# SBUF placement of the window loop's row-sum and nonzero-flag tiles, relative to the buffers of the key/value phase

A Trainium2 kernel in raw Bass, reviewed for correctness before it was run.

## The reference

~~~python
import numpy as np
import jax
import jax.numpy as jnp
def _softmax(x, axis=-1):
    return jax.nn.softmax(x, axis=axis)
def _gelu(x):
    return jax.nn.gelu(x, approximate=True)
def _silu(x):
    return jax.nn.silu(x)
def _sigmoid(x):
    return jax.nn.sigmoid(x)
def _layernorm(x, axis=-1, eps=1e-05):
    m = jnp.mean(x, axis=axis, keepdims=True)
    v = jnp.var(x, axis=axis, keepdims=True)
    return (x - m) / jnp.sqrt(v + eps)
def _scatter_add(tgt, idx, src, axis=0):
    return tgt.at[idx].add(src)
def _segment_sum(src, seg, n):
    return jax.ops.segment_sum(src, seg, n)
kernel_name = 'mk_cond_seq_d1_seqx_r2_7ccbf2'
def setup_inputs(seed: int=0):
    np.random.seed(seed)
    _w = jnp.asarray
    def _rec_inputs():
        import jax
        import jax.numpy as jnp
        _rk = jax.random.key(seed)
        x = 1.648e-05 + 1 * jax.random.normal(jax.random.fold_in(_rk, 1), (128, 128, 512), jnp.float32)
        _lenS = 128 - jax.random.randint(jax.random.fold_in(_rk, 7), (128,), 0, max(1, 128 // 4) + 1, jnp.int32)
        _lenS2 = 128 - jax.random.randint(jax.random.fold_in(_rk, 8), (128,), 0, max(1, 128 // 4) + 1, jnp.int32)
        cond_1024 = 0.00191187 + 0.999416 * jax.random.normal(jax.random.fold_in(_rk, 11), (128, 512), jnp.float32)
        _validS = jnp.arange(128)[None, :] < _lenS[:, None]
        _validS2 = jnp.arange(128)[None, :] < _lenS2[:, None]
        _causal = jnp.tril(jnp.ones((128, 128), dtype=bool))
        mask_BxSxSx11_ik0 = jnp.where(jnp.ones((128, 128, 128, 11), dtype=bool), 0, 1).astype(jnp.int32)
        return (x, cond_1024, mask_BxSxSx11_ik0)
    x, cond_1024, mask_BxSxSx11_ik0 = _rec_inputs()
    def _L0_cond_setup():
        import jax, jax.numpy as jnp
        import numpy as np
        NONGT = 20
        H = 16
        NEG = -9000000000000000.0
        def _gat_attention(self_feat, cond_adj, label_bias, Wq, bq, Wk, bk, Wout, bout):
            B, N, F = self_feat.shape
            ng = min(NONGT, N)
            dh = F // H
            kv = self_feat[:, :ng]
            qh = (self_feat @ Wq.T + bq).reshape(B, N, H, dh)
            kh = (kv @ Wk.T + bk).reshape(B, ng, H, dh)
            aff = jnp.einsum('bnhd,bmhd->bnhm', qh, kh) * (1.0 / np.sqrt(dh))
            mask = cond_adj[:, :, None, :] > 0
            aff = jnp.where(mask, aff, NEG) + label_bias[:, :, None, :]
            w = jax.nn.softmax(aff, axis=-1)
            out_t = jnp.einsum('bnhm,bmf->bnhf', w, kv)
            out = jnp.einsum('bnhf,hgf->bnhg', out_t, Wout) + bout.reshape(H, F // H)
            return out.reshape(B, N, F)
        def _forward(v, q, adj, W_self, b_self, w_bias, b_bias, Wq, bq, Wk, bk, Wout, bout):
            adj_f = adj.astype(jnp.float32)
            exp_v = v
            row_zero = exp_v.sum(-1) == 0
            q_exp = jnp.where(row_zero[..., None], 0.0, q[:, None, :])
            vcq = jnp.concatenate([exp_v, q_exp], axis=-1)
            self_feat = vcq @ W_self.T + b_self
            output = self_feat
            for d in range(2):
                A = adj_f if d == 0 else jnp.swapaxes(adj_f, 1, 2)
                A = A[:, :, :NONGT, :]
                cond = A.sum(-1)
                vb = A @ w_bias + b_bias
                output = output + _gat_attention(self_feat, cond, vb, Wq[d], bq[d], Wk[d], bk[d], Wout[d], bout[d])
            rel = jax.nn.relu(output)
            return exp_v + rel
        key = jax.random.key(seed)
        ks = jax.random.split(key, 8)
        B, N, L, F, Q = (128, 36, 11, 512, 512)
        IN = F + Q
        s = 0.02
        return {'v': jax.random.normal(ks[0], (B, N, F), jnp.float32), 'q': jax.random.normal(ks[1], (B, Q), jnp.float32), 'adj': jax.random.randint(ks[2], (B, N, N, L), 0, 2, jnp.int32), 'W_self': jax.random.normal(ks[3], (F, IN), jnp.float32) * s, 'b_self': jnp.zeros((F,), jnp.float32), 'w_bias': jax.random.normal(ks[4], (L,), jnp.float32) * s, 'b_bias': jnp.zeros((), jnp.float32), 'Wq': jax.random.normal(ks[5], (2, F, F), jnp.float32) * s, 'bq': jnp.zeros((2, F), jnp.float32), 'Wk': jax.random.normal(ks[6], (2, F, F), jnp.float32) * s, 'bk': jnp.zeros((2, F), jnp.float32), 'Wout': jax.random.normal(ks[7], (2, H, F // H, F), jnp.float32) * s, 'bout': jnp.zeros((2, F), jnp.float32)}
    _L0_cond_all = _L0_cond_setup()
    _L0_cond_in = {k: v for k, v in _L0_cond_all.items() if k in ('W_self', 'b_self', 'w_bias', 'b_bias', 'Wq', 'bq', 'Wk', 'bk', 'Wout', 'bout')}
    del _L0_cond_all
    return {'x': x, 'cond_1024': cond_1024, 'mask_BxSxSx11_ik0': mask_BxSxSx11_ik0, 'L0_cond_W_self': _L0_cond_in['W_self'], 'L0_cond_b_self': _L0_cond_in['b_self'], 'L0_cond_w_bias': _L0_cond_in['w_bias'], 'L0_cond_b_bias': _L0_cond_in['b_bias'], 'L0_cond_Wq': _L0_cond_in['Wq'], 'L0_cond_bq': _L0_cond_in['bq'], 'L0_cond_Wk': _L0_cond_in['Wk'], 'L0_cond_bk': _L0_cond_in['bk'], 'L0_cond_Wout': _L0_cond_in['Wout'], 'L0_cond_bout': _L0_cond_in['bout']}
def reference(x, cond_1024, mask_BxSxSx11_ik0, L0_cond_W_self, L0_cond_b_self, L0_cond_w_bias, L0_cond_b_bias, L0_cond_Wq, L0_cond_bq, L0_cond_Wk, L0_cond_bk, L0_cond_Wout, L0_cond_bout):
    import jax
    import jax.numpy as jnp
    def _L0_cond_ref(v, q, adj, W_self, b_self, w_bias, b_bias, Wq, bq, Wk, bk, Wout, bout):
        import jax, jax.numpy as jnp
        import numpy as np
        NONGT = 20
        H = 16
        NEG = -9000000000000000.0
        def _gat_attention(self_feat, cond_adj, label_bias, Wq, bq, Wk, bk, Wout, bout):
            B, N, F = self_feat.shape
            ng = min(NONGT, N)
            dh = F // H
            kv = self_feat[:, :ng]
            qh = (self_feat @ Wq.T + bq).reshape(B, N, H, dh)
            kh = (kv @ Wk.T + bk).reshape(B, ng, H, dh)
            aff = jnp.einsum('bnhd,bmhd->bnhm', qh, kh) * (1.0 / np.sqrt(dh))
            mask = cond_adj[:, :, None, :] > 0
            aff = jnp.where(mask, aff, NEG) + label_bias[:, :, None, :]
            w = jax.nn.softmax(aff, axis=-1)
            out_t = jnp.einsum('bnhm,bmf->bnhf', w, kv)
            out = jnp.einsum('bnhf,hgf->bnhg', out_t, Wout) + bout.reshape(H, F // H)
            return out.reshape(B, N, F)
        def _forward(v, q, adj, W_self, b_self, w_bias, b_bias, Wq, bq, Wk, bk, Wout, bout):
            adj_f = adj.astype(jnp.float32)
            exp_v = v
            row_zero = exp_v.sum(-1) == 0
            q_exp = jnp.where(row_zero[..., None], 0.0, q[:, None, :])
            vcq = jnp.concatenate([exp_v, q_exp], axis=-1)
            self_feat = vcq @ W_self.T + b_self
            output = self_feat
            for d in range(2):
                A = adj_f if d == 0 else jnp.swapaxes(adj_f, 1, 2)
                A = A[:, :, :NONGT, :]
                cond = A.sum(-1)
                vb = A @ w_bias + b_bias
                output = output + _gat_attention(self_feat, cond, vb, Wq[d], bq[d], Wk[d], bk[d], Wout[d], bout[d])
            rel = jax.nn.relu(output)
            return exp_v + rel
        return _forward(v, q, adj, W_self, b_self, w_bias, b_bias, Wq, bq, Wk, bk, Wout, bout)
    x = _L0_cond_ref(x, cond_1024, mask_BxSxSx11_ik0, L0_cond_W_self, L0_cond_b_self, L0_cond_w_bias, L0_cond_b_bias, L0_cond_Wq, L0_cond_bq, L0_cond_Wk, L0_cond_bk, L0_cond_Wout, L0_cond_bout)
    return x
_drawn_inputs = setup_inputs
def setup_inputs(seed=0):
    import zlib
    import numpy as np
    out = dict(_drawn_inputs(seed))
    spreads = {'L0_cond_b_self': (0.0, 0.1),
     'L0_cond_bq': (0.0, 0.1),
     'L0_cond_bk': (0.0, 0.1),
     'L0_cond_bout': (0.0, 0.1)}
    factors = {}
    for name, (base, spread) in spreads.items():
        noise = np.random.default_rng([zlib.crc32(name.encode()), seed]).standard_normal(out[name].shape)
        drawn = base * np.exp(spread * noise) if base else spread * noise
        out[name] = jnp.asarray(drawn.astype(out[name].dtype))
    for name, factor in factors.items():
        out[name] = (out[name] * factor).astype(out[name].dtype)
    return out
~~~

## The kernel before

This version failed with a data race:

~~~text
RaceCondition: Single-core race (core 0)
WRITE(sums) without proper synchronization with prior op READ(kv_fl) which is PE instruction #1978, but this WRITE is only synchronized with PE instructions through #1952.
Prior Instruction I-8034 :  PE Matmult out=[dt.float32@low_banks_set:[[2048, 128], [1, 320]]] in=[dt.float32r@kv_fl_set+1280:[[2560, 128], [1, 320]], dt.float32r@wkv_h_set+256:[[8192, 128], [1, 128]]] start_tensor_calc=False stop_tensor_calc=False tile_size=(128, 128) tile_position=(0, 0) 
Current Instruction I-5471 : ACT Activation wait:S[xs_loaded]>=16 out=[dt.float32@xs_set:[[1024, 128], [1, 512]], dt.float32@sums_set:[[2, 128], [1, 1]]] in=[dt.float32@xs_set:[[1024, 128], [1, 512]], 0, 1, 0] func=ActivationFunctionType.Copy  update:S[summed]++1
~~~

Parts that the change does not touch are left out, as marked.

~~~python
from contextlib import ExitStack
import concourse.bass as bass
from concourse import mybir
ALU = mybir.AluOpType
ACT = mybir.ActivationFunctionType
AX = mybir.AxisListType
F32 = mybir.dt.float32
F32R = mybir.dt.float32r
BF16 = mybir.dt.bfloat16
I32 = mybir.dt.int32
P = 128
Q = 32
NQ = P // Q
H = 16
DIRS = 2
KEYS = 20
NEG = -9000000000000000.0
MASKED = float(NEG)
def chunk_columns(ap, j):
    return ap.rearrange("k (p j) -> k p j", j=NQ)[:, :, j]
def due(count):
    return not (isinstance(count, int) and count <= 0)
# ... lines 23 to 33 left out
HALF_LOADS = 2 * NQ
def load_half_rows(eng, v, n, par, sem):
    HB, MH = v["HB"], v["MH"]
# ... lines 37 to 43 left out
def build(nc, x, cond, adj, W_self, b_self, w_bias, b_bias, Wq, bq, Wk, bk, Wout, bout, out):
    B, N, F = x.shape
    NG = min(KEYS, N)
    L = adj.shape[3]
    C = F // P
    DH = F // H
    SCALE = 1.0 / float(DH) ** 0.5
    HC = P // DH
    KB = 32
    KBLOCKS = B // KB
    KT = KB * NG
    HB = KB // 2
    MH = NG // 2
    HALF = HB * NG
    WH = DIRS * NG
    NW = H * WH // P
    CB = 256
# ... lines 61 to 64 left out
    k_dram = nc.dram_tensor("k_dram", [DIRS * C, P, B, NG], F32, kind="Internal").ap()
    v_dram = nc.dram_tensor("v_dram", [H, DIRS, NG, B, DH], F32, kind="Internal").ap()
    z_dram = nc.dram_tensor("z_dram", [2, 2, DIRS * C, NQ, B * NG], F32, kind="Internal").ap()
    c_dram = nc.dram_tensor("c_dram", [B, F], F32, kind="Internal").ap()
    with ExitStack() as whole:
        def scope(stack):
            def sb(name, shape, dt):
                return stack.enter_context(nc.sbuf_tensor(name, shape, dt))
            def sem(name):
                return stack.enter_context(nc.semaphore(name))
            return sb, sem
        sb, sem = scope(whole)
        low_banks = whole.enter_context(nc.psum_tensor("low_banks", [P, NQ, 512], F32))
        bank = [low_banks[:, i, :] for i in range(NQ)]
        bank += [whole.enter_context(nc.psum_tensor(f"bank{i}", [P, 512], F32))[:] for i in range(NQ, 8)]
# ... lines 80 to 141 left out
def prepare_weights(nc, sb, sem, bank, v):
    B, F, C, CB, SCALE, HALF, MH = (v[n] for n in ("B", "F", "C", "CB", "SCALE", "HALF", "MH"))
# ... lines 144 to 146 left out
    R = F // P
    MATS = 2 * DIRS
# ... lines 149 to 199 left out
    RING = 6
# ... lines 201 to 205 left out
    WS_TURN = turns(C, lambda j: (ws_low, j + 1))
    WQ_TURN = turns(DIRS * C, lambda q: ((wq_even, wq_odd)[q % 2], q // 2 + 1))
    W2_TURN = turns(C, lambda j: ((w2_even, w2_odd)[j % 2], j // 2 + 1))
    COND_TURN, = turns(1, lambda i: (cond_out, 1))
    CT_TURN, = turns(1, lambda i: (ct_out, 1))
    CROW_TURN, = turns(1, lambda i: (crow_out, 1))
    M_TURN = [turns(C, lambda j, n=n: (wkv_low, C * n + j + 1)) for n in range(MATS)]
# ... lines 213 to 459 left out
SMALL_LOADS = 16 * 5
def keys_and_values(nc, sb, sem, bank, v):
    B, F, C, NG, KB, KBLOCKS, HB, MH, HALF, DH, SCALE = (v[n] for n in (
        "B", "F", "C", "NG", "KB", "KBLOCKS", "HB", "MH", "HALF", "DH", "SCALE"))
    ws_h, ws_l, wkv_h, wkv_l, cb, bk_s = (v[n] for n in ("ws_h", "ws_l", "wkv_h", "wkv_l", "cb", "bk_s"))
    HALVES = 2 * KBLOCKS
    NK = DIRS * C
    MQ = HALF // Q
    ZQ = Q // 2
# ... lines 469 to 510 left out
    RING = 6
    SUM_SLOT = 2
    FEAT_SLOT = (4, 6, 8, 10)
    PROJ_SLOT = tuple(s for s in range(5 + 2 * NK) if s != SUM_SLOT and s not in FEAT_SLOT)
    SLOTS = len(PROJ_SLOT) + len(FEAT_SLOT) + 1
# ... lines 516 to 689 left out
        def one_half(blk, n, par, first, last, tail):
            by_conditions(n, 0)
            by_conditions(n, 1)
            if not last:
                conditions(n + 1)
            for j in range(C):
                by_conditions(n, 2 + j)
                if not last:
                    feature_low(n + 1, 1 - par, j)
            by_conditions(n, 6)
            by_conditions(n, 7)
            if not tail:
                add_chunks(n + 2, par)
                x_lows(n + 2, par)
            elif not last:
                pool.wait_ge(pe_feat, C * HALVES)
                v["early_clear"](pool)
            constants_low(n)
        add_chunks(0, 0)
        conditions(0)
        for j in range(C):
            feature_low(0, 0, j)
        add_chunks(1, 1)
        pool.wait_ge(v["cq_out"], 2 * NK)
        halves(pool, one_half)
    def scalar_program(act):
        def feature_high(n, par, j):
            act.wait_ge(feat_out, C * n + j + 1)
            if due(2 * NK * (n - 1)):
                act.wait_ge(pe_kv, 2 * NK * (n - 1))
            nc.scalar.activation(fh[:, par, j, :], fs[:, j % 2, :], ACT.Copy).then_inc(f_high, 1)
        def x_cast(n, par, j):
            act.wait_ge(x_turned, C * n + j + 1)
            act.wait_ge(pe_feat, C * (n - 1))
            nc.scalar.activation(x_cols(xh, j, par), x_cols(xt, j, par), ACT.Copy).then_inc(x_high, 1)
        def key_out(n, par, p):
            act.wait_ge(pe_kv, 2 * NK * n + p + 1)
            if due(16 * (4 * n + p // 2)):
                act.wait_ge(k_stored[p % 2], 16 * (4 * n + p // 2))
            if due(NK * n + p - 1):
                act.wait_ge(by_condition, NK * n + p - 1)
                act.wait_ge(by_bias, NK * n + p - 1)
            nc.scalar.activation(kst[:, p % 2, :], slot_bank(par, PROJ_SLOT[p]), ACT.Identity, scale=SCALE,
                                 bias=bk_s[:, p:p + 1]).then_inc(kv_out, 1)
        def store_key(n, p):
            act.wait_ge(kv_out, 2 * NK * n + p + 1)
            act.dma_start(v["k_dram"][p, :, bass.ds(n * HB, HB), :],
                          kst[:, p % 2, :].rearrange("p (b m) -> p b m", m=NG)).then_inc(k_stored[p % 2], 16)
        def by_biases(n, p):
            if due(NK * n + p - 1):
                act.wait_ge(p_turned, NK * n + p - 1)
            nc.scalar.activation(prod[:, p % 2, 0, :], kst[:, p % 2, :], ACT.Copy,
                                 scale=bq_all[:, p:p + 1]).then_inc(by_bias, 1)
        def constants_high(n):
            act.wait_ge(z_summed, NK * (n + 1))
            if due(n):
                act.wait_ge(z_turned, n)
            nc.scalar.activation(zz[:, 0, :, :, 0:MQ], zs[:], ACT.Copy).then_inc(z_high, 1)
        def value_out(n, par, m):
            act.wait_ge(pe_kv, 2 * NK * n + NK + m + 1)
            if due(NK * n + m - 1):
                act.wait_ge(v_turned, NK * n + m - 1)
            src = slot_bank(par, PROJ_SLOT[NK + m]).rearrange("p (b m) -> p b m", m=NG)
            if m < C:
                nc.scalar.activation(vst[:, m % 2, :, 0:NG], src, ACT.Identity,
                                     bias=v["v_bias"][:, m:m + 1]).then_inc(kv_out, 1)
            else:
                nc.scalar.activation(vst[:, m % 2, :, 0:NG], src, ACT.Copy).then_inc(kv_out, 1)
        def one_half(blk, n, par, first, last, tail):
            for j in range(C):
                key_out(n, par, j)
                store_key(n, j)
                by_biases(n, j)
            for j in range(C):
                key_out(n, par, C + j)
                store_key(n, C + j)
                by_biases(n, C + j)
                if not last:
                    feature_high(n + 1, 1 - par, j)
            for m in range(NK):
                value_out(n, par, m)
                if m < C and not tail:
                    x_cast(n + 2, par, m)
                if m == (2 if last else 5):
                    constants_high(n)
            if tail and not last:
                v["early_sums"](act)
        for j in range(C):
            feature_high(0, 0, j)
        act.wait_ge(v["bk_done"], 1)
        act.wait_ge(v["cq_out"], 2 * NK)
        act.wait_ge(v["bias_done"], 2)
        act.wait_ge(pads_set, 2)
        halves(act, one_half)
    def tensor_program(pe):
        def free(n, par, slot, first, last):
            a = SLOTS * par + slot
            while True:
                a -= RING
                ago, s = divmod(a, SLOTS)
                m = n + (ago - par)
                projected = s in PROJ_SLOT
                if first and ago < par and projected:
                    if a < -SLOTS:
                        return
                    continue
                if last and ago == par and not projected:
                    continue
                break
            if projected:
                pe.wait_ge(kv_out, 2 * NK * m + PROJ_SLOT.index(s) + 1)
            elif s == SUM_SLOT:
                pe.wait_ge(nz_done, m + 2)
            else:
                pe.wait_ge(feat_out, C * (m + 1) + FEAT_SLOT.index(s) + 1)
        def three(dst, wh, wl, mh, ml):
            for j in range(C):
                for k, (a, b) in enumerate(((wh, mh), (wh, ml), (wl, mh))):
                    mm = nc.tensor.matmul(dst, a(j), b(j), start=(j == 0 and k == 0), stop=(j == C - 1 and k == 2))
            return mm
        def sums(n, par):
            pe.wait_ge(chunks_added, (C - 1) * (n + 1))
            nc.tensor.matmul(slot_bank(1 - par, SUM_SLOT), ones[:].bitcast(F32), chunk_sum[:],
                             start=True, stop=True).then_inc(pe_sum, 1)
        def features(n, par, jo):
            if jo == 0:
                pe.wait_ge(x_low, C * n + C)
            three(slot_bank(1 - par, FEAT_SLOT[jo]),
                  lambda j: ws_h[:, j, jo * P:jo * P + P], lambda j: ws_l[:, j, jo * P:jo * P + P],
                  lambda j: x_cols(xh, j, par), lambda j: x_cols(xl, j, par)).then_inc(pe_feat, 1)
        def projection(n, par, p):
            m, c = p // C, p % C
            three(slot_bank(par, PROJ_SLOT[p]),
                  lambda j: wkv_h[:, m, j, c * P:c * P + P], lambda j: wkv_l[:, m, j, c * P:c * P + P],
                  lambda j: fh[:, par, j, :], lambda j: fl[:, par, j, :]).then_inc(pe_kv, 1)
        def one_half(blk, n, par, first, last, tail):
            def project(p):
                free(n, par, PROJ_SLOT[p], first, last)
                projection(n, par, p)
            def next_sums():
                if not last:
                    free(n, par, SUM_SLOT, first, last)
                    sums(n + 1, 1 - par)
            def next_features(jo):
                if not last:
                    free(n, par, FEAT_SLOT[jo], first, last)
                    features(n + 1, 1 - par, jo)
            pe.wait_ge(f_low, C * (n + 1))
            project(0)
            project(1)
            next_sums()
            project(2)
            next_features(0)
            project(3)
            next_features(1)
            project(4)
            next_features(2)
            project(5)
            next_features(3)
            for p in range(6, 2 * NK):
                project(p)
        pe.wait_ge(v["wkv_low"], 2 * DIRS * C)
        sums(0, 0)
        features(0, 0, 0)
        features(0, 0, 1)
        pe.wait_ge(nz_done, 1)
        features(0, 0, 2)
        pe.wait_ge(feat_out, 1)
        features(0, 0, 3)
        halves(pe, one_half)
    return sync_program, vector_program, gpsimd_program, scalar_program, tensor_program
def window_loop(nc, sb, sem, bank, low_banks, v):
    B, N, F, C, NG, L, DH, WH, NW = (v[n] for n in ("B", "N", "F", "C", "NG", "L", "DH", "WH", "NW"))
    ws_h, ws_l, a_rows, key_tile = (v[n] for n in ("ws_h", "ws_l", "a_rows", "key_tile"))
    identity, identity_b = v["identity"], v["identity_b"]
    PAIRS = B // 2
    AGES = 4
    WIN = 2 * AGES
    HU = H // 2
    UN = HU * NG
    HM = H * NG
    NO = DIRS * C
    EDGE = 4
    EG = B // EDGE
    ZK = 4
    SLOTS = 4
    PARTS = ((0, 3), (3, 5))
    assert H * WH == NW * P and NW == 5 and AGES == 4 and N == P
    rows = sb("rows_main", [P, 2, 2 * N // Q, P], F32)
    xt = sb("xt_main", [P, C, WIN, N], F32)
    adj0 = sb("adj0", [P, EDGE * NG, L], I32)
    adj1 = sb("adj1", [EDGE * NG, N, L], I32)
    xs = sb("xs", [P, 2, F], F32)
    wb = sb("wb", [P, L], F32)
    bb = sb("bb", [P, 1], F32)
    vb = sb("vb", [P, N], F32)
    cn = sb("cn", [P, N], F32)
    m0s = sb("m0s", [P, EDGE, NG], F32)
    m1r = sb("m1r", [EDGE * NG, N], F32)
    nzm = sb("nzm", [P, AGES, P], BF16)
    xh = sb("xh_main", [P, C, 2, N], F32R)
    xl = sb("xl_main", [P, C, 2, N], F32R)
    flags = sb("flags", [P, AGES, N], F32R)
    masks = sb("masks", [P, DIRS, WIN, NG], F32)
    kx = sb("kx", [P, 2, NQ, 2 * C, WIN * NG], F32)
    zc = sb("zc", [P, AGES, 2, DIRS * HM], F32R)
    sc = sb("sc", [P, WIN, DIRS * HM], F32)
    wt = sb("wt", [P, 2, NW * P], F32)
    sums = sb("sums", [P, 2], F32)
    nzf = sb("nzf", [P, WIN], F32)
    mx = sb("mx", [P, 2, DIRS * H], F32)
    sm = sb("sm", [P, 2, DIRS * H], F32)
    rs = sb("rs", [P, 2, DIRS * H], F32)
    wtt = sb("wtt", [P, 2, NW, P], F32)
    vbd = sb("vbd", [P, 2, NW, SLOTS, 2 * DH], F32)
    xk = sb("xk", [P, 2, 2, F], F32)
    res = sb("res", [P, 2, 2, F], F32)
    rows_loaded = [sem("rows_loaded0"), sem("rows_loaded1")]
    key_loaded = [sem("key_loaded0"), sem("key_loaded1")]
    xs_loaded = sem("xs_loaded")
    xk_loaded = [sem("xk_loaded0"), sem("xk_loaded1")]
    vbd_loaded = [sem("vbd_loaded0"), sem("vbd_loaded1")]
    c_loaded = [sem("c_loaded0"), sem("c_loaded1")]
    out_stored = [sem("out_stored0"), sem("out_stored1")]
    adj_loaded = [sem("adj0_loaded"), sem("adj1_loaded")]
    edge_consts = sem("edge_consts")
    set_once = sem("set_once")
    cleared = sem("cleared")
    zc_cleared = sem("zc_cleared")
    x_turned = sem("x_turned")
    x_high = sem("x_high")
    x_low = sem("x_low")
    summed = sem("summed")
    nz_ready = sem("nz_ready")
    zc_loaded = [sem("zc_loaded0"), sem("zc_loaded1")]
    pe_e = sem("pe_e")
    e_out = sem("e_out")
    pe_gen = sem("pe_gen")
    gen_taken = sem("gen_taken")
    edge_sum = sem("edge_sum")
    weighed = sem("weighed")
    bias_sum = [sem("bias_sum0"), sem("bias_sum1")]
    masked = sem("masked")
    m_done = [sem("m0_done"), sem("m1_done")]
    pe_m1 = sem("pe_m1")
    mask_set = sem("mask_set")
    pe_s = sem("pe_s")
    s_added = sem("s_added")
    mx_ready = sem("mx_ready")
    s_shifted = sem("s_shifted")
    e_ready = sem("e_ready")
    sum_ready = sem("sum_ready")
    rs_ready = sem("rs_ready")
    wt_ready = sem("wt_ready")
    pe_ta = sem("pe_ta")
    pe_tb = sem("pe_tb")
    wtt_ready = sem("wtt_ready")
    c_scaled = sem("c_scaled")
    pe_self = sem("pe_self")
    pe_out = sem("pe_out")
    out_taken = sem("out_taken")
    clipped = sem("clipped")
    res_ready = sem("res_ready")
    OUT, TURN = bank[6], bank[7]
    MASK = low_banks[:, 0, 2 * UN:2 * UN + EDGE * NG]
    ROUNDS = ((0, 1, 2), (3, 4, 5), (6, 7))
    NR = len(ROUNDS)
    def closing(p):
        return isinstance(p.k, int) and p.n == PAIRS - 1
    def out_bank(p, b):
        return bank[5 - AGES * PAIRS % 2] if closing(p) and b == 0 else OUT
    class Pair:
        def __init__(self, k, c):
            self.k, self.c = k, c
            self.n = 4 * k + c
            self.half = 2 * k + c // 2
            self.par = c % 2
            self.ring = 2 * (c % AGES)
        def back(self, a):
            return Pair(self.k, self.c - a)
        def real(self):
            return not isinstance(self.k, int) or 0 <= self.n < PAIRS
    def ages(t):
        return [a for a in range(AGES - 1, -1, -1) if t.back(a).real()]
    def scored(t, a):
        if isinstance(t.k, int):
            earlier = sum(len(ages(Pair(0, u))) for u in range(t.n))
            return earlier + len([o for o in ages(t) if o >= a])
        return 4 * t.n - 2 - a
    def has_window(t):
        return not isinstance(t.k, int) or 0 <= t.n < PAIRS + AGES - 1
    def window(t):
        ws = [2 * (AGES - 1 - a) for a in ages(t)]
        return min(ws), max(ws) + 2
    def rounds(t):
        if isinstance(t.k, int):
            lo, hi = window(t)
            if hi - lo == 2:
                return (tuple(range(2 * C)),)
            if hi - lo < WIN:
                return (tuple(range(C)), tuple(range(C, 2 * C)))
        return ROUNDS
    def gone(t):
        if isinstance(t.k, int):
            return sum(len(rounds(Pair(u // 4, u % 4))) for u in range(min(t.n, PAIRS + AGES - 1)))
        return NR * t.n - 4
    def round_at(t, place):
        n = len(rounds(t))
        return {1: (0, None, None), 2: (0, None, 1), 3: (0, 1, 2)}[n][place]
    def generated(t, g):
        lo, hi = window(t)
        n, w = len(rounds(t)[g]), (hi - lo) * NG
        return low_banks[:, :, 0:n * w].rearrange("p r (u x) -> p r u x", u=n)
    def taken(t, g):
        lo, hi = window(t)
        r = rounds(t)[g]
        return kx[:, t.par, :, r[0]:r[-1] + 1, lo * NG:hi * NG]
    def unit(t):
        u = t.c % 4
        return u // 2, u % 2
    def edge_group(t):
        return (t.n + 2) // 2 if isinstance(t.k, int) else 2 * t.k + (t.c + 2) // 2
    def has_edges(g):
        return not isinstance(g, int) or 0 <= g < EG
    def slots(eng, body, first):
        for n in range(first, 4):
            body(Pair(n // 4, n % 4))
        with eng.Fori(1, PAIRS // 4 - 1) as k:
            for c in range(4):
                body(Pair(k, c))
        for n in range(PAIRS - 4, PAIRS + 4):
            body(Pair(n // 4, n % 4))
    def all_slots(body, first):
        for n in range(first, PAIRS + 4):
            body(Pair(n // 4, n % 4))
    def value_pieces():
        for c in range(NW):
            for s in range(SLOTS):
                h = 3 * c + s
                yield c, s, max(P * c, WH * h), min(P * c + P, WH * h + WH)
    PIECES = len(list(value_pieces()))
    def load_rows(sp, p):
        q = v["x"][bass.ds(2 * p.n, 2)].rearrange("b (t c) (i k) -> i c (b t) k", c=Q, k=P)
        for i in range(NQ):
            sp.dma_start(rows[Q * i:Q * i + Q, p.par], q[i]).then_inc(rows_loaded[p.par], 16)
    def load_sum_rows(sp, p):
        sp.dma_start(xs[:], v["x"][bass.ds(2 * p.n, 2)].rearrange("b n f -> n b f")).then_inc(xs_loaded, 16)
    def load_keys(sp, t):
        d, hh = unit(t)
        o = C * d + 2 * hh
        lo, hi = window(t)
        b0 = 2 * (t.n - AGES + 1) + lo
        sp.dma_start(key_tile[:, t.par, :, lo * NG:hi * NG],
                     v["k_dram"][o:o + 2, :, bass.ds(b0, hi - lo), :].rearrange("o p b m -> p o (b m)")
                     ).then_inc(key_loaded[t.par], 16)
    def load_edges(sp, g, d):
        a = v["adj"][bass.ds(EDGE * g, EDGE)]
        if d == 0:
            sp.dma_start(adj0[:].rearrange("p (b m) l -> p b (m l)", b=EDGE),
                         a[:, :, 0:NG, :].rearrange("b n m l -> n b (m l)")).then_inc(adj_loaded[0], 16)
        else:
            for b in range(EDGE):
                sp.dma_start(adj1[b * NG:b * NG + NG].rearrange("p n l -> p (n l)"),
                             a[b, 0:NG].rearrange("m n l -> m (n l)")).then_inc(adj_loaded[1], 16)
    def turn_pair(dve, p, chunks):
        for j in chunks:
            block_transpose(nc.vector, xt[:, j, p.ring:p.ring + 2, :].rearrange("p b n -> p (b n)"),
                            rows[:, p.par], j).then_inc(x_turned, 1)
    def early_loads(sp):
        load_rows(sp, Pair(0, 0))
        load_rows(sp, Pair(0, 1))
        load_keys(sp, Pair(0, 0))
        load_keys(sp, Pair(0, 1))
    def late_loads(sp):
        sp.dma_start(wb[:], v["w_bias"].partition_broadcast(P)).then_inc(edge_consts, 16)
        sp.dma_start(bb[:], v["b_bias"].partition_broadcast(P)).then_inc(edge_consts, 16)
        load_edges(sp, 0, 0)
        load_sum_rows(sp, Pair(0, 0))
        load_edges(sp, 0, 1)
    edges = (adj0, adj1)
    def nonzero_rows(dve, p):
        dve.wait_ge(summed, 2 * p.n + 2)
        if p.back(4).real():
            dve.wait_ge(c_scaled, 2 * (p.n - 4) + 2)
            dve.wait_ge(pe_e, p.n - 3)
        nc.vector.tensor_scalar(nzf[:, p.ring:p.ring + 2], sums[:], 0.0, None, ALU.not_equal).then_inc(nz_ready, 1)
        spread = nzm[:, p.c % AGES, 0:2 * ZK].rearrange("p (b z) -> p b z", z=ZK)
        nc.vector.tensor_scalar(spread[:, :, 2:ZK], sums[:].unsqueeze(2).to_broadcast([P, 2, 2]), 0.0, None,
                                ALU.not_equal).then_inc(nz_ready, 1)
    def shape_of(d):
        return edges[d].shape[0], edges[d].shape[1]
    def count_and_weigh(dve, g, d):
        R, X = shape_of(d)
        dve.wait_ge(adj_loaded[d], (16, 16 * EDGE)[d] * (g + 1))
        nc.vector.tensor_reduce(cn[0:R, 0:X], edges[d][:], AX.X, ALU.add).then_inc(edge_sum, 1)
        dve.wait_ge(edge_sum, 2 * g + d + 1)
        nc.vector.tensor_tensor(edges[d][:].bitcast(F32), edges[d][:],
                                wb[0:R, :].unsqueeze(1).to_broadcast([R, X, L]), ALU.mult).then_inc(weighed, 1)
    def total_and_mask(dve, g, d):
        R, X = shape_of(d)
        dve.wait_ge(weighed, 2 * g + d + 1)
        nc.vector.tensor_reduce(vb[0:R, 0:X], edges[d][:].bitcast(F32), AX.X, ALU.add).then_inc(bias_sum[d], 1)
        nc.vector.tensor_scalar(cn[0:R, 0:X], cn[0:R, 0:X], 0.0, MASKED, ALU.is_le, ALU.mult).then_inc(masked, 1)
        dve.wait_ge(bias_sum[d], g + 1)
        dve.wait_ge(masked, 2 * g + d + 1)
        if d == 0:
            if due(g):
                dve.wait_ge(mask_set, 2 * g)
            o = m0s[:].rearrange("p b m -> p (b m)")
        else:
# ... lines 1100 to 1117 left out
    def row_sums(act, p):
# ... lines 1119 to 1121 left out
        for b in range(2):
            nc.scalar.activation(xs[:, b, :], xs[:, b, :], ACT.Copy, accum_out=sums[:, b:b + 1]).then_inc(summed, 1)
    def early_sums(act):
        row_sums(act, Pair(0, 0))
# ... lines 1126 to 1332 left out
    def scalar_program(act):
# ... lines 1334 to 1339 left out
        def scale_condition(p, b):
            if b == 0:
                act.wait_ge(c_loaded[p.par], 16 * (p.half + 1))
            nc.scalar.activation(res[:, p.par, b, :], res[:, p.par, b, :], ACT.Copy,
                                 scale=nzf[:, p.ring + b:p.ring + b + 1]).then_inc(c_scaled, 1)
        def clip(p, b):
            act.wait_ge(out_taken, 2 * p.n + b + 1)
# ... lines 1347 to 1563 left out
_INS = ["x", "cond_1024", "mask_BxSxSx11_ik0", "L0_cond_W_self", "L0_cond_b_self", "L0_cond_w_bias",
        "L0_cond_b_bias", "L0_cond_Wq", "L0_cond_bq", "L0_cond_Wk", "L0_cond_bk", "L0_cond_Wout", "L0_cond_bout"]
def kernel(**inputs):
# ... lines 1567 to 1571 left out
    for name in _INS:
# ... lines 1573 to 1576 left out
        args.append(nc.dram_tensor(f"in_{name}", a.shape, mybir.dt.from_np(a.dtype), kind="ExternalInput").ap())
    args.append(nc.dram_tensor("out_0", inputs["x"].shape, F32, kind="ExternalOutput").ap())
# ... lines 1579 to 1582 left out
~~~

## The change

The window loop computes the first pair's row sums early, on the scalar engine, while the tensor engine still projects the last half of keys and values. The window loop's SBUF tiles reuse the addresses of the key/value phase, so everything touched early must sit where that phase has already finished. The change allocates `sums` and `nzf` right after `nzm`, at the end of the group of small early tiles. They then fall on the storage of the finished input and feature stage instead of on `kv_fl`.

~~~diff
--- before.py
+++ after.py
@@ -886,18 +886,18 @@
     cn = sb("cn", [P, N], F32)
     m0s = sb("m0s", [P, EDGE, NG], F32)
     m1r = sb("m1r", [EDGE * NG, N], F32)
     nzm = sb("nzm", [P, AGES, P], BF16)
+    sums = sb("sums", [P, 2], F32)
+    nzf = sb("nzf", [P, WIN], F32)
     xh = sb("xh_main", [P, C, 2, N], F32R)
     xl = sb("xl_main", [P, C, 2, N], F32R)
     flags = sb("flags", [P, AGES, N], F32R)
     masks = sb("masks", [P, DIRS, WIN, NG], F32)
     kx = sb("kx", [P, 2, NQ, 2 * C, WIN * NG], F32)
     zc = sb("zc", [P, AGES, 2, DIRS * HM], F32R)
     sc = sb("sc", [P, WIN, DIRS * HM], F32)
     wt = sb("wt", [P, 2, NW * P], F32)
-    sums = sb("sums", [P, 2], F32)
-    nzf = sb("nzf", [P, WIN], F32)
     mx = sb("mx", [P, 2, DIRS * H], F32)
     sm = sb("sm", [P, 2, DIRS * H], F32)
     rs = sb("rs", [P, 2, DIRS * H], F32)
     wtt = sb("wtt", [P, 2, NW, P], F32)
~~~

## The check

The check is the build for the chip, then a run in the instruction-level simulator with its race detector on. The run must end, and the outputs must be finite and agree with the reference within bounds. The ways it can end:

A. it passes
B. a data race: two accesses to the same memory (SBUF, PSUM or DRAM) that nothing orders, a PSUM bank conflict among them
C. a semaphore race: a wait that different increments can meet, or an increment or clear that is not ordered with a wait and can change what the wait sees
D. deadlock or hang: instructions wait on each other for ever, whether the build finds the cycle, the simulator stops, or the run times out
E. NaN or inf turns up in an output or on the way
F. wrong values: finite, but they differ from the reference by more than the check allows
G. a read of memory that was never written or still holds another tile's data, or an access out of bounds
H. the build refuses the kernel: no space, an operand or instruction that the hardware rules do not allow, or a check of the builder such as low-precision accumulation
I. the chip stops the program with an error

## The review, before the run

Only allocation order changes. No instruction, wait or increment moves, so the question is which old bytes the new addresses cover and who still uses them.

**Old place.** Per-partition sizes from the window base:
- `rows` 8192, `xt` 16384, `adj0` 3520, `adj1` 5632, `xs` 4096. `xs` ends at 37824.
- `wb`, `bb`, `vb`, `cn`, `m0s`, `m1r` and `nzm` end at about 40752 to 40832, depending on padding.
- `xh`, `xl`, `flags`, `masks`, `kx`, `zc`, `sc` and `wt` add 98560.

The old `sums` therefore lay near 139.3 KB, inside `kv_fl` at parity 1, chunk 0. The last half reads that chunk in every projection.

**What ACT has synchronised with.** `early_sums` runs when `tail and not last`, after the last `value_out` of half n = HALVES-2. That call waits `pe_kv >= 2 * NK * n + NK + m + 1` with m = 7, which is the last projection of that half. Each `three` is 12 matmuls. PE #1952 plus two projections of 12 plus 2 gives #1978, the second matmul of `project(2)` in the last half. This agrees with the race report.

In the PE program, `next_sums()` and `next_features(0..3)` come before `project(6)`. Every read of `chunk_sum`, `xh` and `xl` for the last half is therefore at or before #1952. Any byte last used by the feature stage is safe for ACT to write.

**New place.** `sums` and `nzf` take 40 bytes, or 64 to 128 with padding, and end between about 40792 and 40960. The key/value phase's `xh` and `xl`, indexed as 2 parities x 4 chunks x 320 columns of 4 bytes, are 10240 bytes each. Double-buffered rows and `xt` come to the same size. These four make 40960 bytes, so the new tiles fit if they lead that phase's layout.

The allocations are not shown, so this order is inferred. It is supported by `xs`, at 33.7 to 37.8 KB, having been loaded during the same tail without a report. The placement is also consistent with `early_clear`, gated only by `pe_feat >= C * HALVES`, if `nzm` is among the tiles it clears.

**Other engines on those bytes.**
- Pool's `x_lows` for the last half precede the PE features through `x_low`, and ACT inherits that order through `pe_kv`.
- Pool's `feature_low(n + 1, ...)` precedes `by_conditions(n, 6)` and `by_conditions(n, 7)`. ACT waits `z_summed >= NK * (n + 1)` in `constants_high` at m = 5, before `early_sums`. That should cover Pool through these steps.
- DVE's feature output is covered by `feat_out`, which `feature_high` awaits.

**`nzf`.** DVE writes it in `nonzero_rows` after `summed >= 2 * p.n + 2`. The reuse guards `c_scaled` and `pe_e` are unchanged.

**`sums` counts.** There are two `summed` increments per pair and two `nz_ready` increments per pair. The early pair replaces the first trip and does not add one.

**Shifted tiles.** `xh_main` through `wt` move up by the size of the two tiles; `mx` and later tiles stay. Among the shifted tiles, an early writer could meet a new neighbour only if Pool clears one of them before PE has finished. The ACT and DVE window work on the shifted tiles follows the last `value_out` and value turn, hence the last `pe_kv`. The Pool clearing code is not shown.

**Space, alignment, numerics.** The total is essentially unchanged. Offsets remain multiples of 4, which meets the element-alignment rule in the Trainium skill's "SBUF — State Buffer". Values do not depend on placement.

**Least trusted place.** The end of the dead region near 40960. If weights or `fh` begin below the end of `sums`, the same race returns under another name. The window loop after this point was also not reached in the failing run.

Chances: A 71%, B 19%, C 2%, D 2%, E 1%, F 2%, G 1%, H 2%, I 0%.

Forecast: A

## The result

The version failed with a data race.

~~~text
RaceCondition: Single-core race (core 0)
WRITE(cn) without proper synchronization with prior op READ(cn) which is DVE instruction #344, but this WRITE is only synchronized with DVE instructions through #343.
Prior Instruction I-2933 : DVE TensorScalarPtr wait:S[masked]>=1 out=[dt.float32@m0s_set:[[80, 128], [1, 80]]] in=[dt.float32@vb_set:[[128, 128], [1, 80]], dt.float32@bb_set:[[1, 128], [1, 1]], dt.float32@cn_set:[[128, 128], [1, 80]]] op0=AluOpType.add reverse0=False op1=AluOpType.add reverse1=False apply_transpose=False is_tensor_scalar_addr=False is_scalar_tensor_tensor=True is_tensor_tensor_scan=False negate_second_output=False  update:S[m0_done]++1
Current Instruction I-2945 : DVE TensorReduce wait:S[adj1_loaded]>=64 out=[dt.float32@cn_set:[[128, 80], [1, 128]]] in=[dt.int32@adj1_set:[[1408, 80], [11, 128], [1, 11]]] op=AluOpType.add axis=AxisListType.X  update:S[edge_sum]++1
~~~

## The repair

A later version passed the same check. Against the failing version:

~~~diff
--- before.py
+++ after.py
@@ -1075,18 +1075,22 @@
         nc.vector.tensor_scalar(nzf[:, p.ring:p.ring + 2], sums[:], 0.0, None, ALU.not_equal).then_inc(nz_ready, 1)
         spread = nzm[:, p.c % AGES, 0:2 * ZK].rearrange("p (b z) -> p b z", z=ZK)
         nc.vector.tensor_scalar(spread[:, :, 2:ZK], sums[:].unsqueeze(2).to_broadcast([P, 2, 2]), 0.0, None,
                                 ALU.not_equal).then_inc(nz_ready, 1)
     def shape_of(d):
         return edges[d].shape[0], edges[d].shape[1]
     def count_and_weigh(dve, g, d):
         R, X = shape_of(d)
         dve.wait_ge(adj_loaded[d], (16, 16 * EDGE)[d] * (g + 1))
+        if d == 1:
+            dve.wait_ge(m_done[0], g + 1)
+        elif due(g):
+            dve.wait_ge(m_done[1], g)
         nc.vector.tensor_reduce(cn[0:R, 0:X], edges[d][:], AX.X, ALU.add).then_inc(edge_sum, 1)
         dve.wait_ge(edge_sum, 2 * g + d + 1)
         nc.vector.tensor_tensor(edges[d][:].bitcast(F32), edges[d][:],
                                 wb[0:R, :].unsqueeze(1).to_broadcast([R, X, L]), ALU.mult).then_inc(weighed, 1)
     def total_and_mask(dve, g, d):
         R, X = shape_of(d)
         dve.wait_ge(weighed, 2 * g + d + 1)
         nc.vector.tensor_reduce(vb[0:R, 0:X], edges[d][:].bitcast(F32), AX.X, ALU.add).then_inc(bias_sum[d], 1)
         nc.vector.tensor_scalar(cn[0:R, 0:X], cn[0:R, 0:X], 0.0, MASKED, ALU.is_le, ALU.mult).then_inc(masked, 1)
~~~

## Why

**The fault.** One tile, `cn`, serves both edge directions. `count_and_weigh` writes it, `total_and_mask` changes it in place, and a last DVE instruction reads it to form the direction's mask. In the reported order nothing tells DVE that direction 0's last read is finished before direction 1's `count_and_weigh` writes `cn` again.

**The order in the first edge group.** The waits in the message fix the group.
- `masked>=1` is `2 * g + d + 1` with g = 0, d = 0.
- `adj1_loaded>=64` is `(16, 16 * EDGE)[d] * (g + 1)` with d = 1, EDGE = 4, g = 0.

The DVE events are then:
1. In direction 0, `nc.vector.tensor_reduce(cn[0:R, 0:X], ...)` writes `cn` over 128 partitions and 80 columns.
2. `tensor_scalar(cn[0:R, 0:X], cn[0:R, 0:X], ...)` masks it in place and increments `masked`.
3. DVE waits for `bias_sum[d]` and `masked`. The prior instruction, #344, then reads `vb`, `bb` and `cn`, writes `m0s` and increments `m0_done`. Its own wait covers DVE instructions only through the one that raised `masked`. The in-place mask is the last DVE instruction printed before it, which fits "only synchronized with DVE instructions through #343".
4. In direction 1, `count_and_weigh` waits only on `dve.wait_ge(adj_loaded[d], ...)` before it writes `cn`. That semaphore comes from four DMAs of 16 each and carried no knowledge of #344.
5. `tensor_reduce` writes `cn` over 80 partitions and 128 columns. It overlaps #344's read in partitions 0 to 79, columns 0 to 79.

This is a write after a read on one engine. Program order on DVE did not satisfy the race detector.

**Relation to the change.** The change does not cause it. `cn` is allocated before the moved tiles, the conflict lies within `cn` itself, and these functions are unchanged. The earlier run stopped at the `sums` and `kv_fl` race and did not report this one. The move itself holds up: the passing version keeps `sums` and `nzf` in their new place.

**The repair.** For d = 1, `dve.wait_ge(m_done[0], g + 1)` waits for the semaphore that #344 increments, so the reported read is complete before the write. This is a real ordering, placed directly before the write. It cannot block on itself in the reported order, because the `m0s` instruction precedes it on DVE.

For d = 0 in later groups, `elif due(g): dve.wait_ge(m_done[1], g)` guards the opposite turn, where direction 0 of group g overwrites what direction 1 of group g - 1 read. The guard `due(g)` omits the wait for group 0, which has no earlier reader.

`vb` needs no new wait. Its next write follows `weighed`, raised by a DVE instruction after #344, and the message's "through" wording counts all earlier DVE instructions as covered.

**Not settled.** The direction 1 reader and the increment of `m1_done` are in lines left out. No run shows whether the `elif` wait was needed or whether other DVE waits already covered that turn.

## On a chip

Harm on a chip is not established. The Trainium skill's "VectorE: DVE Perf Modes" measures stale data for a same-engine read after a write with no semaphore, but gives no such measurement for a write after a read, which is the case here. What the run shows is the race detector's objection.

## The review in hindsight

The step that went wrong is the opening one: "No instruction, wait or increment moves, so the question is which old bytes the new addresses cover and who still uses them." It assumed that the rest of the kernel was already free of races. The earlier run had stopped at its first report, so later code had no evidence behind it. The review said as much at the end ("The window loop after this point was also not reached in the failing run") but did not follow it into the printed code.

`count_and_weigh` is printed whole, and `total_and_mask` up to the `else:` of its `if d == 0`; their callers are left out. They show a single `cn` for both directions, and a rewrite guarded only by the DMA semaphore `adj_loaded[d]`. They also show that the code waits on DVE's own semaphores (`edge_sum`, `weighed`, `masked`) between dependent DVE steps, while no printed wait in `count_and_weigh` names `m_done`. The last reader of `cn` is in left-out lines, but `masked` is awaited just before it, which points to it.

The review's stated grounds for a race were chiefly an overlap of addresses, and it did not name this cause. The new placement itself was borne out: the passing version keeps it.

## What to carry to other kernels

When a run stops at its first race, code after that point is unchecked by that run, so review a fix for that race together with the code it lets the run reach. For each scratch tile used in turn by two phases on one engine, find the last reader and the wait before the next first writer. A wait for a DMA's full count proves that the new input is present, but not by itself that the old scratch value has been read. Here the race detector demanded that order although reader and writer were both on DVE.
